# A change to a kernel

A Trainium2 kernel in raw Bass. Each change is traced through the code before it is run; then its result is given, and at the end why.

## The inputs

From the reference program:

~~~python
kernel_name = 'mk_flamingo_gated_d1_seqx_r2_4c112f'
~~~

The reference program's inputs, by name, type and shape:

~~~text
x: float32 [8, 224, 512]
ctx_1024: float32 [8, 750, 512]
g_xattn: float32 [1]
g_ffn: float32 [1]
L0_xattn_Wq: float32 [512, 512]
L0_xattn_Wk: float32 [512, 512]
L0_xattn_Wv: float32 [512, 512]
L0_xattn_Wo: float32 [512, 512]
L0_xattn_bo: float32 [512]
L0_ffn_gate_w: float32 [8, 512]
L0_ffn_gate_b: float32 [8]
L0_ffn_rms_w: float32 [8]
L0_ffn_w1: float32 [8, 512, 1024]
L0_ffn_b1: float32 [8, 1024]
L0_ffn_w2: float32 [8, 1024, 512]
L0_ffn_b2: float32 [8, 512]
~~~

## The kernel

This version passes the check below. Parts that the changes do not touch are left out, as marked.

~~~python
from contextlib import ExitStack
import concourse.bass as bass
from concourse import mybir
ALU = mybir.AluOpType
ACT = mybir.ActivationFunctionType
F32 = mybir.dt.float32
F32R = mybir.dt.float32r
AX = mybir.AxisListType
P = 128
B, NQ, D = 8, 224, 512
NK = 750
H, DH = 8, 64
G = 4
KC = D // P
# ... lines 15 to 23 stand in the diff
TT = N // P
CHUNKS = [(0, 4), (4, 4), (8, 3), (11, 3)]
LN_EPS = 1e-5
# ... lines 27 to 29 left out
def number(item, b):
    kind, db = item[0], item[1]
    n = b + db
# ... lines 33 to 39 stand in the diff
        return n * 8 + (item[2] * 4 + item[3] * 2 + item[4] + 1)
    if kind == "Q":
        return n * 4 + (item[2] * 2 + item[3] + 1)
    if kind == "V":
        return n * 12 + (item[2] * 6 + item[3] + 1)
    if kind == "T":
        return n * 24 + (item[2] * 3 + item[3] + 1)
    if kind in "SRM":
        return n * 16 + (item[2] * 2 + item[3] + 1)
# ... lines 49 to 67 stand in the diff
    ("T", 0, 1, 0): [("A", -1, 1, 0)],
    ("T", 0, 2, 0): [("A", -1, 1, 1)],
    ("T", 0, 3, 0): [("L", 1, 0, 0)],
    ("P", 0, 3): [("A", 1, 0, 0)],
    ("T", 0, 4, 1): [("L", 1, 0, 1)],
    ("T", 0, 4, 2): [("A", 1, 0, 1)],
}
STEPS = "D F0 T0 F1 R0 R1 F2 T1 T2 M0 M1 S0 S1 F3 P"
def body_plan(first, last):
    plan = []
    for h in range(H):
# ... lines 79 to 81 left out
        step = {"S0": [("S", *nxt, 0)], "S1": [("S", *nxt, 1)], "R0": [("R", *inv, 0)], "R1": [("R", *inv, 1)],
                "M0": [("M", *inv, 0)], "M1": [("M", *inv, 1)],
                "D": [("D", 0, h - 1) if h else ("D", -1, H - 1)], "P": [("P", 0, h)]}
        for i in range(3):
            step[f"T{i}"] = [("T", 0, h, i)]
        for i in range(4):
# ... lines 88 to 104 stand in the diff
def banks(plan, before):
    def in_turn(items):
        items = [i for i in items if i[0] in BANKED]
        return [((n - len(items)) % RING, i) for n, i in enumerate(items)]
    last = {bank: item for bank, item in in_turn(before)}
    out = {}
    for bank, item in in_turn(plan):
        out[item] = (bank, last.get(bank))
        last[bank] = item
    return out
def shifted(plan, d):
    return [(i[0], i[1] + d, *i[2:]) for i in plan]
def alone(eng, waits_passed):
    eng.sem_inc(waits_passed, 1)
def flamingo_kernel(nc, x, ctx, g_xattn, g_ffn, Wq, Wk, Wv, Wo, bo, gate_w, gate_b, rms_w, w1, b1, w2, b2, out,
                    x2_scratch, xt_scratch):
    FIRST, MIDDLE, LAST = body_plan(True, False), body_plan(False, False), body_plan(False, True)
    bank_of = {
# ... lines 123 to 129 left out
    with ExitStack() as st:
        def sem(name):
            return st.enter_context(nc.semaphore(name))
        def alloc(stack, name, shape, dt=F32):
            return stack.enter_context(nc.sbuf_tensor(name, shape, dt))
        ident = alloc(st, "ident", [P, P])
        tanh_g = alloc(st, "tanh_g", [P, 2])
        minus_half = alloc(st, "minus_half", [P, 16])
        ps = [st.enter_context(nc.psum_tensor(f"bank{i}", [P, 512], F32)) for i in range(RING)]
        ps_scores = [st.enter_context(nc.psum_tensor(f"scores{i}", [P, 4, 256], F32)) for i in range(2)]
        with ExitStack() as att:
            def a(name, shape, dt=F32):
                return alloc(att, name, shape, dt)
            wk = a("wk", [P, 2, KC, D], F32R)
            wv = a("wv", [P, 2, KC, D], F32R)
            ctxT = a("ctxT", [P, 2, KC, NK], F32R)
            wq = a("wq", [P, 2, KC, D], F32R)
            kst, vst, qst = [None] * 2, [None] * 2, [None] * 2
# ... lines 148 to 161 stand in the diff
            att_sum = a("att_sum", [P, NQ])
            attT = a("attT", [P, 2, H // 2, NQ], F32R)
            xres = a("xres", [P, 2, D])
            yT = a("yT", [P, 2, KC, QT], F32R)
            xa = a("xa", [P, 2, D])
# ... lines 167 to 172 left out
            bo_t = a("bo_t", [P, D])
        ffn = st
        xT = alloc(ffn, "xT", [P, 2, KC, N], F32R)
        w_stage = alloc(ffn, "w_stage", [P, 2, HID])
        w1s = alloc(ffn, "w1s", [P, 2, KC, HID], F32R)
        x2_tile = alloc(ffn, "x2_tile", [P, 2, D])
        h_full = alloc(ffn, "h_full", [P, 2, 512])
        b1T = alloc(ffn, "b1T", [P, NE * HT])
        gate_st = alloc(ffn, "gate_st", [P, KC, P], F32R)
        b2_sum = alloc(ffn, "b2_sum", [P, D])
        scaleb = alloc(ffn, "scaleb", [P, 2, NE])
        hs = alloc(ffn, "hs", [P, 2, HT, 512], F32R)
        w2s = alloc(ffn, "w2s", [P, 2, HT, D], F32R)
        acc = alloc(ffn, "acc", [P, TT, D])
        logits = alloc(ffn, "logits", [P, TT, NE])
        logits_tmp = alloc(ffn, "logits_tmp", [P, TT, NE])
        gate_small = alloc(ffn, "gate_small", [P, 6, TT])
        token_gate = alloc(ffn, "token_gate", [P, TT])
        b1_rows = x2_tile[0:NE * HT, 0, 0:P]
# ... lines 192 to 207 stand in the diff
        xres_biased = sem("xres_biased")
        max_out, exp_out, inv_out = sem("max_out"), sem("exp_out"), sem("inv_out")
        probs_scaled = [sem(f"probs_scaled{i}") for i in range(2)]
        att_hi, att_lo = sem("att_hi"), sem("att_lo")
        x2_stored = [sem(f"x2_stored{i}") for i in range(2)]
        yT_stored = sem("yT_stored")
        xT_loaded = [sem(f"xT_loaded{i}") for i in range(len(CHUNKS))]
        small_loaded, small_set = sem("small_loaded"), sem("small_set")
        scale_loaded = sem("scale_loaded")
        stage_loaded = [sem(f"stage_loaded{i}") for i in range(2)]
        piece_hi, piece_split = sem("piece_hi"), sem("piece_split")
        acc_set = sem("acc_set")
        h_psum, h_act, h_split = sem("h_psum"), sem("h_act"), sem("h_split")
        y_psum, y_added = sem("y_psum"), sem("y_added")
        gate_psum, gate_copied, gate_tr = sem("gate_psum"), sem("gate_copied"), sem("gate_tr")
        gate_step, gate_pow, gate_exp = sem("gate_step"), sem("gate_pow"), sem("gate_exp")
        x2_loaded = [sem(f"x2_loaded{i}") for i in range(2)]
        final_step, out_ready = sem("final_step"), sem("out_ready")
        out_stored = [sem(f"out_stored{i}") for i in range(2)]
        passed = {k: sem(f"{k}_waits_passed") for k in ("sp", "act", "dve", "pool")}
        block = st.enter_context(nc.Block())
        def batches(eng, run):
            run("first", FIRST, 0)
            with eng.Fori(1, B - 1) as b:
                run("middle", MIDDLE, b)
# ... lines 233 to 248 stand in the diff
                sp.dma_start(xres[0:QT, qt, :], x[b, qt * QT:(qt + 1) * QT, :]).then_inc(xres_loaded[qt], 16)
            def store_x2(b, qt):
                sp.wait_ge(lo_out["O"], number(("O", 0, qt), b))
                alone(sp, passed["sp"])
                sp.dma_start(x2_scratch[b, qt * QT:(qt + 1) * QT, :], xres[0:QT, qt, :]).then_inc(x2_stored[qt], 16)
            def store_yT(b, qt):
                sp.wait_ge(lo_out["Y"], number(("Y", 0, qt), b))
                alone(sp, passed["sp"])
# ... lines 257 to 259 left out
            def load_xres_next(b):
                for qt in range(2):
                    sp.wait_ge(x2_stored[qt], b * 16)
                    alone(sp, passed["sp"])
# ... lines 264 to 289 stand in the diff
                    store_x2(b - 1, 0)
                    store_x2(b - 1, 1)
                    load_xres_next(b)
                for qt in range(2):
                    if name != "first":
                        store_yT(b - 1, qt)
                    if name != "last":
                        if name != "first":
                            sp.wait_ge(in_psum["Y"], number(("Y", -1, qt), b))
                            alone(sp, passed["sp"])
# ... lines 300 to 309 stand in the diff
                    sp.wait_ge(piece_split, n - 1)
                    alone(sp, passed["sp"])
                if which == 1:
                    src = w1[e, j * P:(j + 1) * P, :]
                    dst = w_stage[:, j % 2, :]
                else:
                    src = w2[e, 2 * j * P:(2 * j + 2) * P, :].rearrange("(c p) n -> p c n", p=P)
                    dst = w_stage[:, j % 2, :].rearrange("p (c n) -> p c n", c=2)
                sp.dma_start(dst, src).then_inc(stage_loaded[j % 2], 16)
            def load_xT(c):
                t0, nt = CHUNKS[c]
                tokens = slice(t0 * P, (t0 + nt) * P)
# ... lines 322 to 325 left out
            sp.wait_ge(in_psum["V"], number(("V", 0, 1, 5), B - 1))
            sp.wait_ge(in_psum["Q"], number(("Q", 0, 1, 1), B - 1))
            sp.wait_ge(in_psum["P"], number(("P", 0, G - 1), B - 1))
# ... lines 329 to 335 left out
            sp.wait_ge(yT_stored, (B - 1) * 64)
# ... lines 337 to 349 left out
            sp.wait_ge(yT_stored, B * 64)
# ... lines 351 to 369 left out
        def _(pe):
            def three(bank, parts, first=True, last=True):
                n, total = 0, 3 * len(parts)
                for s, m in parts:
                    for i, j in ((0, 0), (0, 1), (1, 0)):
                        mm = pe.matmul(bank, s[i], m[j], start=first and n == 0, stop=last and n == total - 1)
                        n += 1
                return mm
            def transposes(bank, tile, rows, cols):
                for c in range(KC):
                    t = pe.transpose(bank[:, c * rows:(c + 1) * rows], tile[0:rows, c * cols:(c + 1) * cols],
                                     ident[0:rows, 0:rows])
# ... lines 382 to 388 stand in the diff
                n = number(item, b)
                if kind in BANKED:
                    i, before = bank_table[item]
                    bank = ps[i]
# ... lines 393 to 403 stand in the diff
                    pe.wait_ge(ln_out, n_ln(1, b + db, item[2]))
                    last = transposes(bank, xa[:, item[2], :], QT, P)
# ... lines 406 to 416 stand in the diff
                    cols = slice((2 * g + p) * P, (2 * g + p + 1) * P)
                    last = three(bank[:, 0:NQ], [([wq[:, s, c, cols] for s in range(2)],
# ... lines 419 to 425 stand in the diff
                                                         [wv[:, s, c, cols] for s in range(2)]) for c in range(KC)])
                elif kind == "S":
                    _, _, h, qt = item[:4]
                    g, hh = h // G, h % G
                    pe.wait_ge(lo_out["K"], number(("K", db, g, hh // 2, 1), b))
                    pe.wait_ge(lo_out["Q"], number(("Q", db, g, hh // 2), b))
                    if not (isinstance(b, int) and n <= 2):
                        pe.wait_ge(exp_out, n - 2)
                    rows = slice(qt * QT, (qt + 1) * QT)
# ... lines 435 to 438 left out
                elif kind == "T":
                    _, _, h, k = item
                    if k == 0:
                        for qt in range(2):
                            pe.wait_ge(probs_scaled[qt], (b + db) * H + (h + 1))
# ... lines 444 to 449 left out
                elif kind == "P":
# ... lines 451 to 453 left out
                    pe.wait_ge(lo_out["V"], number(("V", db, g, NKT - 1), b))
                    for kt in range(NKT):
                        if kt % 2 == 0:
                            pe.wait_ge(lo_out["T"], number(("T", 0, h, kt // 2), b))
# ... lines 458 to 462 left out
                elif kind == "O":
                    qt = item[2]
                    pe.wait_ge(att_lo, (b + db + 1) * (H // 2))
# ... lines 466 to 479 left out
                last.then_inc(in_psum[kind], 1)
            hb = [ps_scores[i // 2][:, 2 * (i % 2):2 * (i % 2) + 2, :].rearrange("p a n -> p (a n)") for i in range(4)]
            def ffn_in_tile(e, c, t):
                t0, nt = CHUNKS[c]
                if t == 0:
                    pe.wait_ge(piece_split, e * 8 + 4)
                    pe.wait_ge(xT_loaded[c], 32)
                    pe.wait_ge(exp_out, 16 * B)
                k = c * HT + t
                if k >= 4:
                    pe.wait_ge(h_act, e * (4 * HT) + (k - 3))
                three(hb[t % 4][:, 0:nt * P],
                      [([w1s[:, s, kc, t * P:(t + 1) * P] for s in range(2)],
# ... lines 493 to 509 stand in the diff
            batches(pe, batch)
            for item in TAIL_PLAN:
                make(item, B - 1, bank_of["tail"])
# ... lines 513 to 515 left out
            def ffn_out(e, c, ts=None):
                t0, nt = CHUNKS[c]
                for t in ts or range(nt):
# ... lines 519 to 521 left out
                    for ht in range(HT):
# ... lines 523 to 526 left out
                        mm = three(ps[k % 2][:, :], [([hs[:, s, ht, t * P:(t + 1) * P] for s in range(2)],
                                                      [w2s[:, s, ht, :] for s in range(2)])],
                                   first=ht == 0, last=ht == HT - 1)
# ... lines 530 to 537 left out
            pe.wait_ge(lo_out["B"], 3)
            for c, (t0, nt) in enumerate(CHUNKS):
                pe.wait_ge(h_act, e * 4 * HT + 5 + c)
                for kc in range(KC):
                    for s in range(2):
                        mm = pe.matmul(hb[c][:, 0:nt * P], gate_st[:, kc, :], xT[:, s, kc, t0 * P:(t0 + nt) * P],
                                       start=kc == 0 and s == 0, stop=kc == KC - 1 and s == 1)
                mm.then_inc(gate_psum, 1)
            for half in range(2):
                ffn_out(e, 0, (2 * half, 2 * half + 1))
                for c in (2 * half, 2 * half + 1):
# ... lines 549 to 553 left out
                    tr.then_inc(gate_tr, 1)
            for c in range(1, len(CHUNKS)):
                ffn_in(e, c)
# ... lines 557 to 565 stand in the diff
                dve.wait_ge(ln_step, n * 2 - 1)
                alone(dve, passed["dve"])
                dve.bn_aggr(mean_var[0:QT, slot, :], stats[0:QT, slot, :]).then_inc(ln_step, 1)
                dve.wait_ge(ln_step, n * 2)
                dve.tensor_scalar(rstd[0:QT, slot:slot + 1], mean_var[0:QT, slot, 1:2], LN_EPS, None,
                                  ALU.add).then_inc(ln_var, 1)
            def lnorm_apply(which, b, src, dst, slot):
                dve.wait_ge(ln_rstd, n_ln(which, b, slot % 2))
                dve.tensor_scalar(dst, src, mean_var[0:QT, slot, 0:1], rstd[0:QT, slot:slot + 1],
                                  ALU.subtract, ALU.mult).then_inc(ln_out, 1)
            def sub(out, a_, b_):
                return dve.tensor_tensor(out, a_, b_.bitcast(F32), ALU.subtract)
            def drain(item, b, bank_table):
                kind, db = item[0], item[1]
                if kind in "RMDPSO":
                    return special(item, b, bank_table)
                if kind == "L":
                    which, qt = item[2:]
                    if which == 0:
                        dve.wait_ge(x_loaded[qt], (b + db) * 16 + 16)
                        return lnorm_stats(0, b + db, xa[0:QT, qt, :], qt)
                    dve.wait_ge(lo_out["O"], number(("O", db, qt), b))
                    return lnorm_stats(1, b + db, xres[0:QT, qt, :], 2 + qt)
                if kind == "A":
                    which, qt = item[2:]
                    src = xres if which else xa
                    return lnorm_apply(which, b + db, src[0:QT, qt, :], xa[0:QT, qt, :], 2 * which + qt)
                if kind == "W":
# ... lines 594 to 599 stand in the diff
                    if 2 <= t < 6:
                        split_piece(0, 2, t - 2, t + 2)
                    return
                if kind == "B":
                    bank = ps[bank_table[item][0]]
                    dve.wait_ge(in_psum["B"], item[2] + 1)
                    if item[2] == 0:
                        last = dve.tensor_copy(b1T[:, :], bank[:, 0:NE * HT])
                    elif item[2] == 1:
                        dve.wait_ge(small_set, 2)
                        gw = bank[:, 0:KC * NE].rearrange("p (c n) -> p c n", c=KC)
                        dve.tensor_copy(gate_st[:, :, 0:NE], gw).then_inc(gate_step, 1)
                        dve.wait_ge(gate_step, 1)
                        last = sub(gate_st[:, :, NE:2 * NE], gw, gate_st[:, :, 0:NE])
                    else:
                        last = dve.tensor_copy(b2_sum[:, :], bank[:, :])
                    last.then_inc(lo_out["B"], 1)
                    return
# ... lines 618 to 629 stand in the diff
                elif kind == "Y":
                    last = sub(yT[:, 1], bank[:, 0:KC * QT].rearrange("p (c k) -> p c k", c=KC), yT[:, 0])
                elif kind == "K":
                    _, _, g, p, half = item
                    keys = slice(*HALVES[half])
                    n = keys.stop - keys.start
                    sub(kst[g][64:128, 2 * p, keys], bank[0:64, 0:n], kst[g][0:64, 2 * p, keys])
                    last = sub(kst[g][0:64, 2 * p + 1, keys], bank[64:128, 0:n], kst[g][64:128, 2 * p + 1, keys])
                elif kind == "Q":
                    _, _, g, p = item
                    for odd in range(2):
                        src = slice(64 * odd, 64 * odd + 64)
                        for to in range(2):
                            last = dve.scalar_tensor_tensor(
                                qst[g][64 * to:64 * to + 64, 1, 2 * p + odd, :], bank[src, 0:NQ], DH ** -0.5,
                                qst[g][src, 0, 2 * p + odd, :].bitcast(F32), ALU.mult, ALU.subtract)
                elif kind == "V":
                    _, _, g, t = item
# ... lines 648 to 653 left out
                last.then_inc(lo_out[kind], 1)
            def special(item, b, bank_table):
                kind, db = item[0], item[1]
                if kind == "S":
                    _, _, h, qt = item[:4]
                    i = (h % 2) * 2 + qt
                    dve.wait_ge(in_psum["S"], number(item, b))
                    dve.tensor_reduce(neg_max[0:QT, i:i + 1], ps_scores[qt][0:QT, 0:3, 0:SK], AX.XY, ALU.max,
                                      negate=True).then_inc(max_out, 1)
                elif kind == "R":
                    _, _, h, qt = item[:4]
                    i = (h % 2) * 2 + qt
                    dve.wait_ge(exp_out, number(item, b))
                    dve.reciprocal(row_inv[0:QT, i:i + 1], row_sum[0:QT, i:i + 1]).then_inc(inv_out, 1)
                elif kind == "M":
                    _, _, h, qt = item
                    i = (h % 2) * 2 + qt
                    if SCALER[qt] == "dve":
                        dve.wait_ge(inv_out, number(item, b))
                        dve.tensor_scalar(probs[0:QT, i, :], probs[0:QT, i, :], row_inv[0:QT, i:i + 1], None,
                                          ALU.mult).then_inc(probs_scaled[qt], 1)
                elif kind == "D":
                    h = item[2]
                    n = number(item, b)
                    bank = ps[bank_table[("P", db, h)][0]] if ("P", db, h) in bank_table else ps[RING - 1]
                    rows = slice(64 * (h % 2), 64 * (h % 2) + 64)
                    dve.wait_ge(hi_out["P"], n)
                    if h % 2 == 0 and not (isinstance(b, int) and n == 1):
                        dve.wait_ge(att_lo, (b + db) * (H // 2) + h // 2)
                    last = dve.tensor_tensor(att_sum[rows, :], bank[rows, 0:NQ], att_tmp[rows, :], ALU.add)
                    last.then_inc(lo_out["P"], 1)
                elif kind == "O":
                    qt = item[2]
                    n = number(item, b)
                    dve.wait_ge(in_psum["O"], n)
                    dve.wait_ge(xres_biased, n)
# ... lines 690 to 702 stand in the diff
            def split_piece(e, which, j, n):
                dve.wait_ge(stage_loaded[j % 2], e * 64 + (16 * (j // 2 + 1) + 32 * (which - 1)))
                if which == 1:
                    dst = [w1s[:, s, j, :] for s in range(2)]
                else:
                    dst = [w2s[:, s, 2 * j:2 * j + 2, :].rearrange("p c n -> p (c n)") for s in range(2)]
                dve.tensor_copy(dst[0], w_stage[:, j % 2, :]).then_inc(piece_hi, 1)
                dve.wait_ge(piece_hi, n + 1)
                sub(dst[1], w_stage[:, j % 2, :], dst[0]).then_inc(piece_split, 1)
            def hidden_tile(e, c, t):
                nt = CHUNKS[c][1]
                dve.wait_ge(h_act, e * (4 * HT) + (c * HT + t + 1))
                sub(hs[:, 1, t, 0:nt * P], h_full[:, t % 2, 0:nt * P], hs[:, 0, t, 0:nt * P]).then_inc(h_split, 1)
            def batch(name, plan, b):
                for item in plan:
                    drain(item, b, bank_of[name])
# ... lines 719 to 725 left out
            def add_up(e, k):
# ... lines 727 to 730 left out
                dve.tensor_tensor(acc[:, k, :], ps[k % 2][:, :], acc[:, k, :], ALU.add).then_inc(y_added, 1)
# ... lines 732 to 780 left out
            def result(k):
                dve.wait_ge(y_added, e * TT + k + 1)
                dve.wait_ge(x2_loaded[k % 2], 16 * (k // 2 + 1))
                dve.scalar_tensor_tensor(x2_tile[:, k % 2, :], acc[:, k, :], token_gate[:, k:k + 1],
                                         x2_tile[:, k % 2, :], ALU.mult, ALU.add).then_inc(out_ready, 1)
# ... lines 786 to 798 left out
        def _(act):
            def copy(dst, src, scale=1.0):
                return act.activation(dst, src, ACT.Copy, scale=scale)
            def hi(item, b, bank_table):
                kind, db = item[0], item[1]
                if kind == "M" and SCALER[item[3]] == "act":
                    _, _, h, qt = item
                    i = (h % 2) * 2 + qt
                    act.wait_ge(inv_out, number(item, b))
                    alone(act, passed["act"])
                    copy(probs[0:QT, i, :], probs[0:QT, i, :],
                         scale=row_inv[0:QT, i:i + 1]).then_inc(probs_scaled[qt], 1)
# ... lines 811 to 816 stand in the diff
                if kind == "S":
                    _, _, h, qt = item[:4]
                    i = (h % 2) * 2 + qt
                    act.wait_ge(max_out, n)
                    if not (isinstance(b, int) and n <= 4):
                        act.wait_ge(in_psum["T"], number(("T", db, h, 2), b) - 6)
# ... lines 823 to 827 left out
                if kind == "P":
                    here, there = (0, 64) if item[2] % 2 == 0 else (64, 0)
                    act.wait_ge(in_psum["P"], n)
                    if not (isinstance(b, int) and n <= 2):
                        act.wait_ge(lo_out["P"], n - 2)
                    copy(att_tmp[here:here + 64, :],
                         ps[bank_table[item][0]][there:there + 64, 0:NQ]).then_inc(hi_out["P"], 1)
# ... lines 835 to 848 stand in the diff
                    last = copy(xnT[:, 0, :, cols], bank[:, 0:KC * QT].rearrange("p (c k) -> p c k", c=KC))
                elif kind == "Y":
                    if item[2] == 1:
                        act.wait_ge(yT_stored, (b + db) * 64 + 32)
                    elif not (isinstance(b, int) and b + db == 0):
                        act.wait_ge(yT_stored, (b + db) * 64)
                    last = copy(yT[:, 0], bank[:, 0:KC * QT].rearrange("p (c k) -> p c k", c=KC))
                elif kind == "K":
                    _, _, g, p, half = item
                    keys = slice(*HALVES[half])
                    n = keys.stop - keys.start
                    copy(kst[g][0:64, 2 * p, keys], bank[0:64, 0:n])
                    last = copy(kst[g][64:128, 2 * p + 1, keys], bank[64:128, 0:n])
                elif kind == "Q":
                    _, _, g, p = item
# ... lines 864 to 867 left out
                elif kind == "V":
                    _, _, g, t = item
                    last = copy(vst[g][0:KT, t, :, 0::3, :],
                                bank[0:KT, 0:G * DH].rearrange("p (a s d) -> p a s d", a=2, s=2))
                elif kind == "T":
                    k = item[3]
                    last = copy(probsT[0:KT, 0, k, :], bank[0:KT, 0:2 * NQ])
                last.then_inc(hi_out[kind], 1)
            hb = [ps_scores[i // 2][:, 2 * (i % 2):2 * (i % 2) + 2, :].rearrange("p a n -> p (a n)") for i in range(4)]
            def gelu_tile(e, c, t):
# ... lines 878 to 882 left out
                alone(act, passed["act"])
                bias = b1T[:, bass.ds(e * HT + t, 1)]
                act.activation(h_full[:, t % 2, 0:nt * P], hb[t % 4][:, 0:nt * P], ACT.Gelu, bias=bias)
                act.activation(hs[:, 0, t, 0:nt * P], hb[t % 4][:, 0:nt * P], ACT.Gelu, bias=bias).then_inc(h_act, 1)
# ... lines 887 to 901 stand in the diff
                hi(item, B - 1, bank_of["tail"])
            with act.Fori(0, NE - 1) as e:
# ... lines 904 to 907 left out
            for c, (t0, nt) in enumerate(CHUNKS):
# ... lines 909 to 912 left out
                copy(h_full[0:16, c % 2, 0:nt * P], hb[c][0:16, 0:nt * P]).then_inc(gate_copied, 1)
# ... lines 914 to 920 left out
        def _(pool):
# ... lines 922 to 931 left out
            def handle(item, b):
                kind, db = item[0], item[1]
                if kind == "M" and SCALER[item[3]] == "pool":
                    _, _, h, qt = item[:4]
                    i = (h % 2) * 2 + qt
                    pool.wait_ge(inv_out, number(item, b))
# ... lines 938 to 940 left out
                elif kind == "D" and item[2] % 2:
                    pair = item[2] // 2
                    n = (b + db) * (H // 2) + (pair + 1)
                    pool.wait_ge(lo_out["P"], number(item, b))
                    if pair == 0 and not (isinstance(b, int) and b == 0):
                        pool.wait_ge(in_psum["O"], (b + db) * 2)
                    alone(pool, passed["pool"])
                    pool.tensor_copy(attT[:, 0, pair, :], att_sum[:, :]).then_inc(att_hi, 1)
                    pool.wait_ge(att_hi, n)
                    pool.tensor_tensor(attT[:, 1, pair, :], att_sum[:, :], attT[:, 0, pair, :].bitcast(F32),
                                       ALU.subtract).then_inc(att_lo, 1)
                    if pair == 1:
                        bias_x(b)
                elif kind == "Z":
                    pool.wait_ge(in_psum["V"], number(("V", 0, 1, 5), B - 1))
                    pool.wait_ge(in_psum["Q"], number(("Q", 0, 1, 1), B - 1))
                    pool.wait_ge(in_psum["P"], number(("P", 0, G - 1), B - 1))
                    pool.memset(ones8, 1.0).then_inc(small_set, 1)
                    pool.memset(gate_st[:, :, :].bitcast(F32), 0.0).then_inc(small_set, 1)
# ... lines 960 to 965 stand in the diff
                    pool.wait_ge(xres_loaded[qt], b * 16 + 16)
                    pool.tensor_tensor(xres[0:QT, qt, :], xres[0:QT, qt, :], bo_t[0:QT, :],
# ... lines 968 to 979 stand in the diff
            batches(pool, batch)
            for item in TAIL_PLAN:
                handle(item, B - 1)
            pool.wait_ge(lo_out["B"], 3)
            for qt in range(2):
                pool.wait_ge(x2_stored[qt], B * 16)
            pool.wait_ge(yT_stored, B * 64)
            for t0, nt in CHUNKS:
                pool.tensor_copy(acc[:, t0:t0 + nt, :],
                                 b2_sum[:, :].unsqueeze(1).to_broadcast([P, nt, D])).then_inc(acc_set, 1)
# ... lines 990 to 992 left out
def n_ln(which, b, qt):
# ... lines 994 to 997 left out
    if isinstance(b, int) and b == B - 1:
        return 4 * B - 2 + qt + 1
    return b * 4 + (qt + 5)
_INS = ['x', 'ctx_1024', 'g_xattn', 'g_ffn', 'L0_xattn_Wq', 'L0_xattn_Wk', 'L0_xattn_Wv', 'L0_xattn_Wo',
        'L0_xattn_bo', 'L0_ffn_gate_w', 'L0_ffn_gate_b', 'L0_ffn_rms_w', 'L0_ffn_w1', 'L0_ffn_b1', 'L0_ffn_w2',
        'L0_ffn_b2']
def kernel(**inputs):
    import numpy as _np
    import concourse.bacc as _bacc
    from concourse import mybir as _mybir
    from concourse.bass_utils import run_bass_kernel_spmd as _run
    nc = _bacc.Bacc("TRN2", target_bir_lowering=False, num_devices=1)
# ... lines 1010 to 1015 stand in the diff
    args.append(nc.dram_tensor("x2_scratch", (B, NQ, D), F32, kind="Internal").ap())
    args.append(nc.dram_tensor("xt_scratch", (2, P, KC, B, NQ), F32, kind="Internal").ap())
# ... lines 1018 to 1020 left out
~~~

## The check

Each version is built for the chip and then run in the instruction-level simulator with its race detector on. The run must end, and the outputs must be finite and agree with the reference within bounds. A version can fail by a data race, a semaphore race, a deadlock, NaN or inf, wrong values, a read of memory that it has not written, or a refusal by the build. The simulator fills memory that was never written with NaN and refuses most reads of bytes that still belong to an earlier tile.

## Change 1, to the kernel above

~~~diff
--- before.py
+++ after.py
@@ -15,9 +15,9 @@
 QT = NQ // 2
 KT = NK // 6
 NKT = NK // KT
-CR = 3
 SK = NK // 3
 HALVES = [(0, 376), (376, NK)]
+HK = 376
 N = B * NQ
 NE, HID = 8, 1024
 HT = HID // P
@@ -33,7 +33,7 @@
     if kind == "B":
         return item[2] + 1
     if kind == "C":
-        return n * NKT + (item[2] + 1)
+        return n * 2 * KC + (item[2] * KC + item[3] + 1)
     if kind in ("X", "O", "Y"):
         return n * 2 + (item[2] + 1)
     if kind == "K":
@@ -49,19 +49,20 @@
     assert kind in "PD"
     return n * 8 + (item[2] + 1)
 SCALER = ("act", "pool")
-BANKED = "CXKQVTOYPB"
+BANKED = "XKQVTOYPB"
 RING = 4
 FILL = [
     [[("K", 0, 1, 0, 0), ("Q", 0, 1, 0)], [("K", 0, 1, 0, 1)], [], [("O", -1, 0)]],
     [[], [], [("K", 0, 1, 1, 0)], [("O", -1, 1), ("V", 0, 1, 0), ("Y", -1, 0), ("K", 0, 1, 1, 1), ("V", 0, 1, 1)]],
     [[], [], [("V", 0, 1, 2)], []],
-    [[("V", 0, 1, 3)], [("V", 0, 1, 4), ("Y", -1, 1), ("C", 1, 0), ("Q", 0, 1, 1)], [("C", 1, 1)], [("V", 0, 1, 5)]],
-    [[], [("V", 1, 0, 0), ("C", 1, 2), ("C", 1, 3), ("C", 1, 4)],
-     [("X", 1, 0)], [("V", 1, 0, 1), ("K", 1, 0, 0, 0), ("V", 1, 0, 2)]],
-    [[("X", 1, 1)], [("C", 1, 5)], [], []],
-    [[("K", 1, 0, 0, 1)], [("Q", 1, 0, 0)], [("K", 1, 0, 1, 0)], [("V", 1, 0, 3), ("K", 1, 0, 1, 1)]],
+    [[("V", 0, 1, 3)], [("V", 0, 1, 4), ("Y", -1, 1), ("Q", 0, 1, 1)], [], [("V", 0, 1, 5)]],
+    [[], [], [("X", 1, 0)], [("V", 1, 0, 0), ("V", 1, 0, 1), ("K", 1, 0, 0, 0), ("V", 1, 0, 2)]],
+    [[("X", 1, 1)], [], [("K", 1, 0, 1, 0)], []],
+    [[("K", 1, 0, 0, 1)], [("Q", 1, 0, 0)], [], [("V", 1, 0, 3), ("K", 1, 0, 1, 1)]],
     [[], [("Q", 1, 0, 1)], [("V", 1, 0, 4), ("V", 1, 0, 5)], []],
 ]
+CTX_SPLIT = {("V", 0, 1, 5): [("C", 1, 0, c) for c in range(KC)],
+             ("V", 1, 0, 2): [("C", 1, 1, c) for c in range(KC)]}
 NORMS = {
     ("O", -1, 0): [("L", -1, 1, 0)],
     ("O", -1, 1): [("L", -1, 1, 1)],
@@ -88,17 +89,22 @@
             step[f"F{i}"] = fill[i]
         items = sum((step[i] for i in STEPS.split()), [])
         for item in items:
-            plan += [item] + NORMS.get(item, [])
+            plan += [item] + NORMS.get(item, []) + CTX_SPLIT.get(item, [])
         if last and h >= G:
             plan.append(("W", 0, h - G))
             plan += {G: [("Z", 0)], G + 2: [("B", 0, 0), ("B", 0, 1), ("B", 0, 2)]}.get(h, [])
     return [i for i in plan if not (first and i[1] < 0) and not (last and i[1] > 0)]
-HEAD_PLAN = [("L", 0, 0, 0), ("L", 0, 0, 1), ("A", 0, 0, 0), ("A", 0, 0, 1), ("C", 0, 0), ("C", 0, 1), ("X", 0, 0),
-             ("C", 0, 2), ("X", 0, 1), ("C", 0, 3), ("C", 0, 4), ("K", 0, 0, 0, 0), ("C", 0, 5), ("K", 0, 0, 0, 1),
-             ("Q", 0, 0, 0), ("K", 0, 0, 1, 0), ("S", 0, 0, 0), ("S", 0, 0, 1), ("V", 0, 0, 0), ("V", 0, 0, 1),
-             ("K", 0, 0, 1, 1), ("M", 0, 0, 0), ("M", 0, 0, 1), ("R", 0, 0, 0), ("R", 0, 0, 1), ("Q", 0, 0, 1),
-             ("S", 0, 1, 0), ("V", 0, 0, 2), ("V", 0, 0, 3), ("S", 0, 1, 1), ("V", 0, 0, 4), ("V", 0, 0, 5)]
-SPLIT_AT = [("X", 0, 0), ("C", 0, 3)]
+WEIGHT_PIECES = [("wk", 0), ("wq", 0), ("wv", 0), ("wk", 1), ("wq", 1), ("wv", 1), ("wo", 0), ("wo", 1)]
+POOL_PIECES = (2, 4, 5, 6, 7)
+GW = G * DH
+HEAD_PLAN = ([("N", 0, 0)] + [("C", 0, 0, c) for c in range(KC)]
+             + [("K", 0, 0, 0, 0), ("L", 0, 0, 0), ("L", 0, 0, 1), ("A", 0, 0, 0), ("A", 0, 0, 1), ("K", 0, 0, 1, 0),
+                ("X", 0, 0), ("X", 0, 1), ("N", 0, 1), ("N", 0, 2)]
+             + [("C", 0, 1, c) for c in range(KC)]
+             + [("Q", 0, 0, 0), ("K", 0, 0, 0, 1), ("K", 0, 0, 1, 1), ("Q", 0, 0, 1), ("S", 0, 0, 0), ("S", 0, 0, 1),
+                ("N", 0, 3), ("N", 0, 4), ("V", 0, 0, 0), ("M", 0, 0, 0), ("M", 0, 0, 1), ("R", 0, 0, 0), ("R", 0, 0, 1),
+                ("V", 0, 0, 1), ("S", 0, 1, 0), ("N", 0, 5), ("V", 0, 0, 2), ("V", 0, 0, 3), ("S", 0, 1, 1),
+                ("V", 0, 0, 4), ("V", 0, 0, 5), ("N", 0, 6), ("N", 0, 7)])
 TAIL_PLAN = ([("D", 0, H - 1), ("H", 0, 0), ("O", 0, 0), ("L", 0, 1, 0), ("O", 0, 1), ("H", 0, 1), ("L", 0, 1, 1),
               ("A", 0, 1, 0), ("A", 0, 1, 1), ("H", 0, 2), ("Y", 0, 0), ("Y", 0, 1)]
              + [("H", 0, t) for t in range(3, HT)])
@@ -148,14 +154,16 @@
             kst[0] = a("keys0", [P, G, NK], F32R)
             vst[0] = a("values0", [P, NKT, G // 2, 4, DH], F32R)
             qst[0] = a("queries0", [P, 2, G, NQ], F32R)
-            ctx_raw = a("ctx_raw", [P, CR, D])
+            ctx_raw = a("ctx_raw", [P, KC, HK])
             xnT = a("xnT", [P, 2, KC, NQ], F32R)
+            with ExitStack() as staging:
+                ctx_head = alloc(staging, "ctx_head", [P, KC, NK - HK])
             kst[1] = a("keys1", [P, G, NK], F32R)
             vst[1] = a("values1", [P, NKT, G // 2, 4, DH], F32R)
             qst[1] = a("queries1", [P, 2, G, NQ], F32R)
             wo = a("wo", [P, 2, KC, D], F32R)
             with ExitStack() as staging:
-                w_raw = alloc(staging, "w_raw", [P, 4, KC, D])
+                w_raw = alloc(staging, "w_raw", [P, len(WEIGHT_PIECES), KC, GW])
             probs = a("probs", [P, 4, NK])
             probsT = a("probsT", [P, 2, 3, 2 * NQ], F32R)
             att_tmp = a("att_tmp", [P, NQ])
@@ -192,16 +200,16 @@
         gate_rows = x2_tile[0:NE, 1, :]
         b2_rows = h_full[0:NE, 0, :]
         ones8 = h_full[0:NE, 1, 0:P]
-        in_psum = {k: sem(f"{k}_in_psum") for k in "CXKQVTOYSPB"}
+        in_psum = {k: sem(f"{k}_in_psum") for k in "XKQVTOYSPB"}
         hi_out = {k: sem(f"{k}_hi_out") for k in "CXKQVTYP"}
         lo_out = {k: sem(f"{k}_lo_out") for k in "CXKQVTOYPB"}
         consts_set = sem("consts_set")
         g_loaded, tanh_done = sem("g_loaded"), sem("tanh_done")
         bo_loaded, bo_scaled = sem("bo_loaded"), sem("bo_scaled")
-        w_loaded = [sem(f"w_loaded{i}") for i in range(4)]
+        w_loaded = [sem(f"w_loaded{i}") for i in range(len(WEIGHT_PIECES))]
         w_hi, w_lo = sem("w_hi"), sem("w_lo")
         pool_w_hi, pool_w_lo = sem("pool_w_hi"), sem("pool_w_lo")
-        ctx_loaded = [sem(f"ctx_loaded{i}") for i in range(CR)]
+        ctx_loaded = [sem(f"ctx_loaded{i}") for i in range(2)]
         x_loaded = [sem(f"x_loaded{i}") for i in range(2)]
         xres_loaded = [sem(f"xres_loaded{i}") for i in range(2)]
         ln_step, ln_var, ln_rstd, ln_out = sem("ln_step"), sem("ln_var"), sem("ln_rstd"), sem("ln_out")
@@ -233,16 +241,20 @@
             run("last", LAST, B - 1)
         @block.sync
         def _(sp):
-            def load_ctx(b, t):
+            def load_ctx(b, half):
                 if isinstance(b, int) and b == 0:
-                    if t >= CR:
-                        sp.wait_ge(in_psum["C"], t + 1 - CR)
+                    dst = ctx_head if half else ctx_raw
                 else:
-                    sp.wait_ge(in_psum["C"], b * NKT + (t + 1 - CR))
+                    sp.wait_ge(lo_out["C"], b * 2 * KC + half * KC)
                     alone(sp, passed["sp"])
-                sp.dma_start(ctx_raw[0:KT, t % CR, :], ctx[b, t * KT:(t + 1) * KT, :]).then_inc(ctx_loaded[t % CR], 16)
-            def load_w(i, w):
-                sp.dma_start(w_raw[:, i], w.rearrange("(c p) n -> p c n", p=P)).then_inc(w_loaded[i], 16)
+                    dst = ctx_raw
+                k0, k1 = HALVES[half]
+                sp.dma_start(dst[:, :, 0:k1 - k0], ctx[b, :, :, k0:k1]).then_inc(ctx_loaded[half], 16)
+            def load_w(i):
+                name, g = WEIGHT_PIECES[i]
+                w = {"wk": Wk, "wq": Wq, "wv": Wv, "wo": Wo}[name]
+                sp.dma_start(w_raw[:, i], w.rearrange("(c p) n -> p c n", p=P)[:, :, g * GW:(g + 1) * GW]
+                             ).then_inc(w_loaded[i], 16)
             def load_x(b, qt):
                 sp.dma_start(xa[0:QT, qt, :], x[b, qt * QT:(qt + 1) * QT, :]).then_inc(x_loaded[qt], 16)
             def load_xres(b, qt):
@@ -264,26 +276,22 @@
                     sp.wait_ge(ln_out, b * 4 + (qt + 1))
                     alone(sp, passed["sp"])
                     load_xres(b, qt)
+            load_w(0)
+            load_ctx(0, 0)
+            for qt in range(2):
+                load_x(0, qt)
+            load_w(1)
+            load_ctx(0, 1)
+            for i in range(2, len(WEIGHT_PIECES)):
+                load_w(i)
             sp.dma_start(tanh_g[:, 0:1], g_xattn.partition_broadcast(P)).then_inc(g_loaded, 16)
             sp.dma_start(tanh_g[:, 1:2], g_ffn.partition_broadcast(P)).then_inc(g_loaded, 16)
-            load_ctx(0, 0)
-            load_ctx(0, 1)
-            for qt in range(2):
-                load_x(0, qt)
-            load_w(0, Wk)
-            for t in range(2, NKT):
-                load_ctx(0, t)
-            load_w(1, Wq)
-            load_w(2, Wv)
-            load_w(3, Wo)
             sp.dma_start(bo_t[:, :], bo.partition_broadcast(P)).then_inc(bo_loaded, 16)
             def batch(name, plan, b):
                 if name != "last":
-                    for t in range(CR):
-                        load_ctx(b + 1, t)
+                    load_ctx(b + 1, 0)
                 if name == "first":
-                    sp.wait_ge(w_lo, 2)
-                    sp.wait_ge(pool_w_lo, 2)
+                    sp.wait_ge(pool_w_lo, len(POOL_PIECES))
                     for qt in range(2):
                         load_xres(b, qt)
                 else:
@@ -300,10 +308,8 @@
                         sp.wait_ge(in_psum["X"], number(("X", 0, qt), b))
                         alone(sp, passed["sp"])
                         load_x(b + 1, qt)
-                        load_ctx(b + 1, CR + qt)
                 if name != "last":
-                    for t in range(CR + 2, NKT):
-                        load_ctx(b + 1, t)
+                    load_ctx(b + 1, 1)
             batches(sp, batch)
             def load_piece(e, which, j, n):
                 if not (isinstance(n, int) and n < 2):
@@ -382,7 +388,7 @@
                 return t
             def make(item, b, bank_table):
                 kind = item[0]
-                if kind in "RMDLAWZ":
+                if kind in "RMDLAWZCN":
                     return
                 if kind == "H":
                     return ffn_in_tile(0, 0, item[2])
@@ -393,11 +399,7 @@
                     if before is not None:
                         pe.wait_ge(lo_out[before[0]], number(before, b))
                 db = item[1]
-                if kind == "C":
-                    t = item[2]
-                    pe.wait_ge(ctx_loaded[t % CR], (b + db) * (16 * NKT // CR) + 16 * (t // CR + 1))
-                    last = transposes(bank, ctx_raw[:, t % CR, :], KT, P)
-                elif kind == "X":
+                if kind == "X":
                     pe.wait_ge(ln_out, n_ln(0, b + db, item[2]))
                     last = transposes(bank, xa[:, item[2], :], QT, P)
                 elif kind == "Y":
@@ -406,11 +408,13 @@
                 elif kind == "K":
                     _, _, g, p, half = item
                     k0, k1 = HALVES[half]
-                    pe.wait_ge(lo_out["C"], number(("C", db, (k1 - 1) // KT), b))
                     cols = slice((2 * g + p) * P, (2 * g + p + 1) * P)
                     keys = slice(k0, k1)
-                    last = three(bank[:, 0:k1 - k0], [([wk[:, s, c, cols] for s in range(2)],
-                                                    [ctxT[:, s, c, keys] for s in range(2)]) for c in range(KC)])
+                    for c in range(KC):
+                        pe.wait_ge(lo_out["C"], number(("C", db, half, c), b))
+                        last = three(bank[:, 0:k1 - k0], [([wk[:, s, c, cols] for s in range(2)],
+                                                           [ctxT[:, s, c, keys] for s in range(2)])],
+                                     first=c == 0, last=c == KC - 1)
                 elif kind == "Q":
                     _, _, g, p = item
                     pe.wait_ge(lo_out["X"], number(("X", db, 1), b))
@@ -419,7 +423,7 @@
                                                   [xnT[:, s, c, :] for s in range(2)]) for c in range(KC)])
                 elif kind == "V":
                     _, _, g, t = item
-                    pe.wait_ge(lo_out["C"], number(("C", db, t), b))
+                    pe.wait_ge(lo_out["C"], number(("C", db, int((t + 1) * KT > HK), KC - 1), b))
                     keys = slice(t * KT, (t + 1) * KT)
                     cols = slice(g * G * DH, (g + 1) * G * DH)
                     last = three(bank[0:KT, 0:G * DH], [([ctxT[:, s, c, keys] for s in range(2)],
@@ -493,17 +497,14 @@
                         [xT[:, s, kc, t0 * P:(t0 + nt) * P] for s in range(2)]) for kc in range(KC)]
                       ).then_inc(h_psum, 1)
             pe.wait_ge(consts_set, 3)
-            waited_w = set()
             for item in HEAD_PLAN:
-                w = {"K": 0, "Q": 1, "V": 2}.get(item[0])
-                if w is not None and w not in waited_w:
-                    waited_w.add(w)
-                    if w < 2:
-                        pe.wait_ge(w_lo, w + 1)
-                    else:
-                        pe.wait_ge(pool_w_lo, 1)
+                if item[0] in "KQ":
+                    pe.wait_ge(w_lo, 2 if item[0] == "Q" else 1)
+                elif item[0] == "V":
+                    pe.wait_ge(pool_w_lo, 1)
                 make(item, 0, bank_of["head"])
-            pe.wait_ge(pool_w_lo, 2)
+            pe.wait_ge(w_lo, 3)
+            pe.wait_ge(pool_w_lo, len(POOL_PIECES))
             def batch(name, plan, b):
                 for item in plan:
                     make(item, b, bank_of[name])
@@ -557,9 +558,14 @@
                 ffn_out(e, c)
         @block.vector
         def _(dve):
-            def split_w(i, w):
-                dve.wait_ge(w_hi, i + 1)
-                dve.tensor_tensor(w[:, 1], w_raw[:, i], w[:, 0].bitcast(F32), ALU.subtract).then_inc(w_lo, 1)
+            def split_w(i):
+                name, g = WEIGHT_PIECES[i]
+                w = {"wk": wk, "wq": wq}[name]
+                n = 1 + [k for k in range(len(WEIGHT_PIECES)) if k not in POOL_PIECES].index(i)
+                cols = slice(g * GW, (g + 1) * GW)
+                dve.wait_ge(w_hi, n)
+                dve.tensor_tensor(w[:, 1, :, cols], w_raw[:, i], w[:, 0, :, cols].bitcast(F32),
+                                  ALU.subtract).then_inc(w_lo, 1)
             def lnorm_stats(which, b, src, slot):
                 n = n_ln(which, b, slot % 2)
                 dve.bn_stats(stats[0:QT, slot, :], src).then_inc(ln_step, 1)
@@ -594,6 +600,18 @@
                     return split_piece(0, 1, item[2], item[2])
                 if kind == "Z":
                     return
+                if kind == "N":
+                    if item[2] not in POOL_PIECES:
+                        split_w(item[2])
+                    return
+                if kind == "C":
+                    if db == 0:
+                        _, _, half, c = item
+                        k0, k1 = HALVES[half]
+                        dve.wait_ge(hi_out["C"], number(item, b))
+                        sub(ctxT[:, 1, c, k0:k1], (ctx_head if half else ctx_raw)[:, c, 0:k1 - k0],
+                            ctxT[:, 0, c, k0:k1]).then_inc(lo_out["C"], 1)
+                    return
                 if kind == "H":
                     t = item[2]
                     hidden_tile(0, 0, t)
@@ -618,12 +636,7 @@
                 bank = ps[bank_table[item][0]]
                 n = number(item, b)
                 dve.wait_ge(hi_out[kind], n)
-                if kind == "C":
-                    t = item[2]
-                    cols = slice(t * KT, (t + 1) * KT)
-                    last = sub(ctxT[:, 1, :, cols], bank[:, 0:KC * KT].rearrange("p (c k) -> p c k", c=KC),
-                               ctxT[:, 0, :, cols])
-                elif kind == "X":
+                if kind == "X":
                     cols = slice(item[2] * QT, (item[2] + 1) * QT)
                     last = sub(xnT[:, 1, :, cols], bank[:, 0:KC * QT].rearrange("p (c k) -> p c k", c=KC),
                                xnT[:, 0, :, cols])
@@ -690,13 +703,8 @@
                     dve.scalar_tensor_tensor(xres[0:QT, qt, :], ps[bank_table[item][0]][0:QT, :], tanh_g[0:QT, 0:1],
                                              xres[0:QT, qt, :], ALU.mult, ALU.add).then_inc(lo_out["O"], 1)
             dve.wait_ge(consts_set, 3)
-            todo = [wk, wq]
-            k = 0
             for item in HEAD_PLAN:
                 drain(item, 0, bank_of["head"])
-                if item in SPLIT_AT:
-                    split_w(k, todo[k])
-                    k += 1
             dve.wait_ge(bo_loaded, 16)
             dve.wait_ge(tanh_done, 1)
             dve.tensor_scalar(bo_t[:, :], bo_t[:, :], tanh_g[:, 0:1], None, ALU.mult).then_inc(bo_scaled, 1)
@@ -811,6 +819,21 @@
                     return
                 if kind in "RMDLAWOZB":
                     return
+                if kind == "N":
+                    name, g = WEIGHT_PIECES[item[2]]
+                    if item[2] not in POOL_PIECES:
+                        w = {"wk": wk, "wq": wq}[name]
+                        act.wait_ge(w_loaded[item[2]], 16)
+                        copy(w[:, 0, :, g * GW:(g + 1) * GW], w_raw[:, item[2]]).then_inc(w_hi, 1)
+                    return
+                if kind == "C":
+                    if db == 0:
+                        _, _, half, c = item
+                        k0, k1 = HALVES[half]
+                        act.wait_ge(ctx_loaded[half], 16)
+                        copy(ctxT[:, 0, c, k0:k1],
+                             (ctx_head if half else ctx_raw)[:, c, 0:k1 - k0]).then_inc(hi_out["C"], 1)
+                    return
                 if kind == "H":
                     return gelu_tile(0, 0, item[2])
                 n = number(item, b)
@@ -835,14 +858,7 @@
                     return
                 bank = ps[bank_table[item][0]]
                 act.wait_ge(in_psum[kind], n)
-                if kind == "C":
-                    t = item[2]
-                    if db:
-                        act.wait_ge(in_psum["K"], number(("K", 0, 1, 1, 1), b))
-                        act.wait_ge(in_psum["V"], number(("V", 0, 1, t), b))
-                    last = copy(ctxT[:, 0, :, t * KT:(t + 1) * KT],
-                                bank[:, 0:KC * KT].rearrange("p (c k) -> p c k", c=KC))
-                elif kind == "X":
+                if kind == "X":
                     if db:
                         act.wait_ge(in_psum["Q"], number(("Q", 0, 1, 1), b))
                     cols = slice(item[2] * QT, (item[2] + 1) * QT)
@@ -887,15 +903,10 @@
             def gelu(e, c):
                 for t in range(HT):
                     gelu_tile(e, c, t)
+            for item in HEAD_PLAN:
+                hi(item, 0, bank_of["head"])
             act.wait_ge(g_loaded, 32)
             act.activation(tanh_g[:, :], tanh_g[:, :], ACT.Tanh).then_inc(tanh_done, 1)
-            order = {SPLIT_AT[0]: (0, wk), SPLIT_AT[1]: (1, wq)}
-            for item in HEAD_PLAN:
-                hi(item, 0, bank_of["head"])
-                if item in order:
-                    i, w = order[item]
-                    act.wait_ge(w_loaded[i], 16)
-                    copy(w[:, 0], w_raw[:, i]).then_inc(w_hi, 1)
             batches(act, lambda name, plan, b: [hi(item, b, bank_of[name]) for item in plan])
             act.wait_ge(lo_out["B"], 1)
             for item in TAIL_PLAN:
@@ -960,6 +971,29 @@
                 elif kind == "L":
                     which, qt = item[2:]
                     inv_sqrt(which, b + db, 2 * which + qt)
+                elif kind == "N" and item[2] in POOL_PIECES:
+                    name, g = WEIGHT_PIECES[item[2]]
+                    w = {"wq": wq, "wv": wv, "wo": wo}[name]
+                    cols = slice(g * GW, (g + 1) * GW)
+                    n = POOL_PIECES.index(item[2]) + 1
+                    pool.wait_ge(w_loaded[item[2]], 16)
+                    pool.tensor_copy(w[:, 0, :, cols], w_raw[:, item[2]]).then_inc(pool_w_hi, 1)
+                    pool.wait_ge(pool_w_hi, n)
+                    pool.tensor_tensor(w[:, 1, :, cols], w_raw[:, item[2]], w[:, 0, :, cols].bitcast(F32),
+                                       ALU.subtract).then_inc(pool_w_lo, 1)
+                elif kind == "C" and db:
+                    _, _, half, c = item
+                    k0, k1 = HALVES[half]
+                    if c == 0:
+                        pool.wait_ge(in_psum["K"], number(("K", 0, 1, 1, half), b))
+                        pool.wait_ge(in_psum["V"], number(("V", 0, 1, 5 if half else 3), b))
+                        pool.wait_ge(ctx_loaded[half], (b + db) * 16 + 16)
+                    alone(pool, passed["pool"])
+                    pool.tensor_copy(ctxT[:, 0, c, k0:k1], ctx_raw[:, c, 0:k1 - k0]).then_inc(hi_out["C"], 1)
+                    pool.wait_ge(hi_out["C"], number(item, b))
+                    alone(pool, passed["pool"])
+                    pool.tensor_tensor(ctxT[:, 1, c, k0:k1], ctx_raw[:, c, 0:k1 - k0],
+                                       ctxT[:, 0, c, k0:k1].bitcast(F32), ALU.subtract).then_inc(lo_out["C"], 1)
             def bias_x(b):
                 pool.wait_ge(bo_scaled, 1)
                 for qt in range(2):
@@ -968,12 +1002,6 @@
                                        ALU.add).then_inc(xres_biased, 1)
             for item in HEAD_PLAN:
                 handle(item, 0)
-                if item == ("L", 0, 0, 1):
-                    for i, w in ((2, wv), (3, wo)):
-                        pool.wait_ge(w_loaded[i], 16)
-                        pool.tensor_copy(w[:, 0], w_raw[:, i]).then_inc(pool_w_hi, 1)
-                        pool.wait_ge(pool_w_hi, i - 1)
-                        pool.tensor_tensor(w[:, 1], w_raw[:, i], w[:, 0].bitcast(F32), ALU.subtract).then_inc(pool_w_lo, 1)
             def batch(name, plan, b):
                 for item in plan:
                     handle(item, b)
@@ -1010,6 +1038,8 @@
     arrays, args = {}, []
     for name in _INS:
         a = _np.ascontiguousarray(inputs[name])
+        if name == "ctx_1024":
+            a = _np.ascontiguousarray(a.reshape(B, NK, KC, P).transpose(0, 3, 2, 1))
         arrays[f"in_{name}"] = a
         args.append(nc.dram_tensor(f"in_{name}", a.shape, _mybir.dt.from_np(a.dtype), kind="ExternalInput").ap())
     args.append(nc.dram_tensor("out_0", (B, NQ, D), F32, kind="ExternalOutput").ap())
~~~

### Trace

**Step 1. The hunks in order.**
- Constants: `CR` goes, `HK = 376` comes.
- `number`: C counts 8 per batch, by half and chunk. The K, Q and V returns stand outside the changed lines.
- `BANKED` loses C, so the four-bank ring turns differently. `FILL` drops C and moves `("K", 1, 0, 1, 0)` from h=6 to h=5. `CTX_SPLIT` is new.
- `body_plan` appends `CTX_SPLIT`. `HEAD_PLAN` is rewritten with N items, C by half, and a new K order.
- SBUF: `ctx_raw` [P,4,376], `ctx_head` [P,4,374] over `keys1`, `w_raw` [P,8,4,256].
- Semaphores: `in_psum["C"]` goes, `w_loaded` 4→8, `ctx_loaded` 3→2.
- SP: loads by half and by weight piece, new waits on `lo_out["C"]` and `pool_w_lo`.
- PE: no C; K waits per chunk; V waits by half; head weight waits.
- DVE and ACT: N and C in the head, the rest of C removed. `tanh_g` moves after the head on ACT.
- Pool: N for pieces 2,4,5,6,7, and C for db=1.
- Host: ctx is transposed to [B,P,KC,NK].

**Step 2. Shapes and space.** The host array puts element c*128+p at [b,p,c,k], and `ctx[b, :, :, k0:k1]` fills `dst[:, :, 0:k1 - k0]` with 376 or 374 columns. Both match. `w_raw` is 8*4*256*4 = 32768 B, as 4*4*512*4 was. `ctx_raw` falls from 6144 to 6016 B. `ctx_head` takes 5984 B and is released before `keys1` (12000 B) takes the same base. There is no growth beyond that. Copies from F32 to F32R run on ACT and Pool, SBUF to SBUF, which is legal; Pool touches no PSUM here.

**Step 3. Does `keys1` overwrite `ctx_head` too early?** ACT writes `kst[1]` after `in_psum["K"]` for g=1. PE issues that K after the head's half-1 Ks, which hold `pe.wait_ge(lo_out["C"], number(("C", db, half, c), b))` up to 8. DVE's last read of `ctx_head` is what increments to 8, so the overlay is ordered.

**Step 4. Does `probs` overwrite unsplit `w_raw` pieces?** Piece i lies at 4096*i. Probs slots 0 and 1 cover 0..6000, pieces 0 and 1. The S scores need Q, and Q needs `w_lo` 2. Slots 2 and 3 cover 6000..12000, down into piece 2; PE passes `pe.wait_ge(pool_w_lo, 1)` at V before S(0,1,0). `probsT`, from 12000 on, is written after T, which follows `w_lo` 3 and `pool_w_lo` 5. `xres` starts at 31712 inside piece 7, and SP waits for `pool_w_lo` 5. All of these are ordered.

**Step 5. Next batch's context.** For b=0 SP waits `lo_out["C"]` ≥ 8 before half 0 of batch 1, and ≥ 12 before half 1 reuses `ctx_raw`. Pool's half-0 rewrite of `ctxT` waits for V(0,1,3), whose keys 375..500 include key 375, and for K(0,1,1,0). V with t=2 reads 250..375 and needs half 0 only; t=3 takes half 1. The counts for these agree, also in a middle batch, where SP waits for (b+1)*8 and then (b+1)*8+4.

**Step 6. The K counts against the new K order.** The printed return is `return n * 8 + (item[2] * 4 + item[3] * 2 + item[4] + 1)`, with the item ("K", db, g, p, half). So K(0,0,0,0)=1, K(0,0,0,1)=2, K(0,0,1,0)=3, K(0,0,1,1)=4. The old head issued them as 1,2,3,4. The new head issues K(0,0,0,0), K(0,0,1,0), K(0,0,0,1), K(0,0,1,1), that is 1,3,2,4. PE adds one per item with `last.then_inc(in_psum[kind], 1)`. Is the third increment reachable while ACT waits for it?

**Step 7. Head run by hand.**
- ACT: N0 sets `w_hi`=1, four C copies follow, then K(0,0,0,0) passes with `in_psum["K"]` ≥ 1 and gives `hi_out["K"]`=1. L and A are skipped. At K(0,0,1,0) it meets `act.wait_ge(in_psum[kind], n)` with n=3.
- PE: K(0,0,0,0) makes the count 1, and K(0,0,1,0) makes it 2. X(0,0) and X(0,1) use the last two fresh banks and transpose. N and C return at once. The next item is Q(0,0,0), ahead of K(0,0,0,1). It needs `pe.wait_ge(w_lo, 2 if item[0] == "Q" else 1)`, so `w_lo` ≥ 2, and also `lo_out["X"]` of 2.
- `w_lo`=2 comes from `split_w(1)` on DVE, behind `dve.wait_ge(w_hi, n)` with n=2. ACT raises `w_hi` to 2 at N(0,1), which stands after K(0,0,1,0) in its stream. ACT has not passed that item.
- DVE is itself held at K(0,0,1,0) by `hi_out["K"]` ≥ 3, while the count is 1.
- `lo_out["X"]` also needs ACT's X copies, behind the same wait.

PE waits for ACT and DVE, ACT waits for a third K from PE. No other instruction increments `in_psum["K"]`. The cycle closes on every schedule.

**Step 8. Could it be avoided by an item elsewhere?** The diff context around the K return shows only the C line changed, so the numbering stays. The same inversion sits in `FILL`: K(1,0,1,0) at h=5 precedes K(1,0,0,1) at h=6. That is never reached.

**Step 9. Remaining places.** `banks` gives the final banked item bank 3, and every plan still ends in P(0,7), so D's fallback `ps[RING - 1]` holds. `three` per chunk starts only at c=0 and stops at c=3, one accumulation group in one bank. `w_hi` indices 1,2,3 suit pieces 0,1,3. `lo_out["C"]` has DVE as producer for 1..8 and Pool afterwards, and Pool's first C waits on K counts that follow from 8, so no two producers compete. Moving `tanh_g` is harmless, since `bo_scaled` waits for `tanh_done` and ACT needs no `bo_t` in the head.

**Step 10. Weighing.** The overlays and the context reload look ordered, and nothing printed points to a refusal or a race in the few instructions that precede the stall. The certain fault is the K order: ACT will wait for `in_psum["K"]` = 3 with PE stopped at Q(0,0,0) at count 2. The forecast is a deadlock in the head, before any output is produced.

Verdict before the run: it deadlocks (chance of passing: 3 in 100).

### Result

The version deadlocked.

~~~text
DeadlockException: Deadlock detected!
simulate(): machine quiescent with 29 timeline(s) still parked — deadlock:
  core 0 I-451: parked on SemWait { wait: SyncWait { sync_type: semaphore, id: 142, ant_name: Some("w_lo"), wait_mode: sem_ge_imm, wait_value: Some(2), wait_reg: None }, receive_overhead_ns: 12 }
  core 0 I-4978: parked on SemWait { wait: SyncWait { sync_type: semaphore, id: 112, ant_name: Some("K_hi_out"), wait_mode: sem_ge_imm, wait_value: Some(3), wait_reg: None }, receive_overhead_ns: 7 }
  core 0 I-6432: parked on SemWait { wait: SyncWait { sync_type: semaphore, id: 101, ant_name: Some("K_in_psum"), wait_mode: sem_ge_imm, wait_value: Some(3), wait_reg: None }, receive_overhead_ns: 8 }
[cut]
~~~

## Trying a fix

Step 7 found this: `w_lo` 2 is PE's wait at Q(0,0,0), `K_hi_out` 3 DVE's and `K_in_psum` 3 ACT's, both at K(0,0,1,0). `number` must follow issue order: half before p for group 0, in `HEAD_PLAN` and `FILL` alike; group 1 stays p before half.

~~~diff
--- before.py
+++ after.py
@@ -38,5 +38,6 @@
         return n * 2 + (item[2] + 1)
     if kind == "K":
-        return n * 8 + (item[2] * 4 + item[3] * 2 + item[4] + 1)
+        g, p, half = item[2:]
+        return n * 8 + (g * 4 + (p * 2 + half if g else half * 2 + p) + 1)
     if kind == "Q":
         return n * 4 + (item[2] * 2 + item[3] + 1)
~~~

Group 0 now counts 1, 2, 3, 4 in issue order in the head and in the next-batch items; group 1 keeps 5 to 8. S of head 0 now waits for 3, which covers both halves of pair 0 and is issued before S at h=6. Pool's waits name group 1 and do not move. No memory is added. The risk is a second fault in the overlays, the context reload or left-out lines, hidden so far by the early stall. Chance of passing: 87 in 100.

The patched version passed the check.

The run confirms that the stall is gone. The patch cures the fault: it changes numbers only, adds no engine wait, and gives up no part of the change. `FILL` needs no edit, because its group 0 and group 1 orders both match the new formula. The forecast's "issued before S at h=6" rests on the left-out lines that set `nxt`. The patched version was not run on a chip.

## Why change 1 failed

The rule, from the code, is that each K item adds one to its counters, so its number is exact only when it equals its issue position. A lower number lets a wait pass before the item is done. A higher number waits for a later item, and that deadlocks when the later item needs the waiting one, as here. Before the change the same formula was safe, because the head and `FILL` both issued group 0's K items as 1, 2, 3, 4.

A chip would be harmed too (not run): the waits cannot be met, and the Trainium skill's page "Debugging Trainium Hangs" lists unsatisfiable semaphore waits as a cause of hangs.

The trace in hindsight. The forecast of a deadlock was right. Steps 6 and 7 decided it. Step 8's second inversion, K(1,0,1,0) before K(1,0,0,1), was real and never reached. The patched version keeps that issue order, but its formula numbers the two items 2 and 3 within their batch, so it is no inversion there.

One step is false. Step 9 says "every plan still ends in P(0,7)". That holds, among banked items, only for the three body plans: `HEAD_PLAN`'s last banked item is ("V", 0, 0, 5) and `TAIL_PLAN`'s is ("Y", 0, 1). The fallback bank is used only after a body plan, so nothing follows from it.

The failing run stopped before it could test the body's overlays or the context reload. The patched version keeps the lines of steps 3 to 5 and passed the check with them.

To carry over. When a change reorders items whose waits compare a shared counter with a number computed from the item's indices, list the issue order in each plan and compare it with the numbers. Where they do not run 1, 2, 3 and so on, check whether a wait passes too early, or waits for a later item that depends on it.
